# A change to a kernel

A Trainium2 kernel in raw Bass. Each change is traced through the code before it is run; then its result is given, and at the end why.

## The inputs

From the reference program:

~~~python
kernel_name = 'mk_decoder_preln_d1_seqx_r4_8a4c88'
~~~

The reference program's inputs, by name, type and shape:

~~~text
x: float32 [4, 1024, 256]
ctx_1024: float32 [4, 154, 256]
L0_attn_W_in: float32 [256, 1024]
L0_attn_conv_w: float32 [512, 4]
L0_attn_conv_b: float32 [512]
L0_attn_W_x: float32 [512, 32]
L0_attn_W_dt: float32 [512, 512]
L0_attn_b_dt: float32 [512]
L0_attn_A_log: float32 [512, 16]
L0_attn_D: float32 [512]
L0_attn_W_out: float32 [512, 256]
L0_xattn_hW: float32 [256, 256]
L0_xattn_hb: float32 [256]
L0_xattn_cW: float32 [256, 256]
L0_xattn_cb: float32 [256]
L0_xattn_qW: float32 [256, 256]
L0_xattn_qb: float32 [256]
L0_xattn_kW: float32 [256, 256]
L0_xattn_kb: float32 [256]
L0_xattn_vW: float32 [256, 256]
L0_xattn_vb: float32 [256]
L0_xattn_oW: float32 [256, 256]
L0_xattn_ob: float32 [256]
L0_ffn_norm_weight: float32 [256]
L0_ffn_gate_weight: bfloat16 [8, 256]
L0_ffn_gate_bias: bfloat16 [8]
L0_ffn_mlp1_weight: bfloat16 [8, 512, 256]
L0_ffn_mlp1_bias: bfloat16 [8, 512]
L0_ffn_mlp2_weight: bfloat16 [8, 256, 256]
L0_ffn_mlp2_bias: bfloat16 [8, 256]
~~~

## The kernel

This version passes the check below. Parts that the changes do not touch are left out, as marked.

~~~python
from contextlib import ExitStack
import concourse.bass as bass
from concourse import mybir
F32 = mybir.dt.float32
BF16 = mybir.dt.bfloat16
U32 = mybir.dt.uint32
ACT = mybir.ActivationFunctionType
ALU = mybir.AluOpType
AX_X = mybir.AxisListType.X
P = 128
HALF = 512
EPS = 1e-5
# ... lines 13 to 15 left out
def decoder_layer(nc, t, out):
    B, S, D = t["x"].shape
    DI = t["W_dt"].shape[0]
    N = t["A_log"].shape[1]
    KTAPS = t["conv_w"].shape[1]
    PAD = KTAPS - 1
    E = t["gate_wT"].shape[1]
    I = t["mlp2_wT"].shape[1]
    LK = t["ctxT"].shape[1] // B
    DK, CT, TT = D // P, DI // P, S // P
    NH = S // HALF
    TH = TT // NH
    KEYS = LK // 2
# ... lines 29 to 38 left out
    with ExitStack() as ctx:
# ... lines 40 to 56 left out
        norm_w = sb("norm_w", [P, D])
# ... lines 58 to 64 left out
        minus_half = sb("minus_half", [P, TT])
        iota = sb("iota", [P, 1, E])
        shift = sb("shift", [P, 3])
        xt = sb("xt", [P, TT, D])
        xnT = sb("xnT", [P, DK, S])
# ... lines 70 to 76 left out
        xn_a = stage[:, :, D:2 * D]
        xn_c = stage[:, :, 0:D]
        xc16 = sb("xc16", [P, TT, D], BF16)
# ... lines 80 to 83 left out
        ve = sb("ve", [P, TT])
        rstd = sb("rstd", [P, TT])
        ssq = sb("ssq", [P, TT])
        mx = sb("mx", [P, TT])
        negm = sb("negm", [P, TT])
        rsum = sb("rsum", [P, TT])
# ... lines 90 to 99 left out
        TANH_AT = 8192
        NORM_AT = TANH_AT - 8 * TT
        stats = work[:, NORM_AT:NORM_AT + 6 * TT].rearrange("p (a n) -> p a n", n=6)
        mv = work[:, NORM_AT + 6 * TT:TANH_AT].rearrange("p (a n) -> p a n", n=2)
        assert 6912 + S <= NORM_AT
        tanh = work[:, TANH_AT:TANH_AT + 2 * S].rearrange("p (r t) -> p r t", r=2)
        xcT = dt[:, 0:DK, :]
        probs = work[:, 0:TT * LK].rearrange("p (a k) -> p a k", a=TT)
        probsT = work[:, 2048:4096].rearrange("p (k t) -> p k t", k=2)
        square = work[:, 4096:5120].bitcast(BF16).rearrange("p (a d) -> p a d", a=TT)
        nf = work[:, 5120:6144].bitcast(BF16).rearrange("p (a d) -> p a d", a=TT)
# ... lines 111 to 148 left out
        ps = ctx.enter_context(nc.psum_tensor("ps", [P, 8, HALF], F32))
# ... lines 150 to 163 left out
        x_in = [sem("x_in0"), sem("x_in1")]
# ... lines 165 to 174 left out
        ve_ready = [sem(f"ve_ready{n}") for n in range(4)]
        rstd_ready = [sem(f"rstd_ready{n}") for n in range(4)]
        xn_a_ready = sem("xn_a_ready")
        xn_c_ready = sem("xn_c_ready")
        mm_ready = sem("mm_ready")
        act_freed = sem("act_freed")
        dve_freed = sem("dve_freed")
# ... lines 182 to 203 left out
        mix_taken = sem("mix_taken")
        out_ready = sem("out_ready")
        gate_tanh = sem("gate_tanh")
        gated = [sem("gated_low"), sem("gated_high")]
        negm_ready = sem("negm_ready")
        exp_probs = sem("exp_probs")
        probs_ready = sem("probs_ready")
        x16_ready = sem("x16_ready")
        ssq_ready = sem("ssq_ready")
        nf_ready = sem("nf_ready")
        gap_ready = sem("gap_ready")
        gap_exp = sem("gap_exp")
# ... lines 216 to 249 stand in the diff
                return ps[:, self.banks[self.jobs.index(job)], :]
            def wait_mm(self, eng, job):
                eng.wait_ge(mm_ready, self.before[0] + self.jobs.index(job) + 1)
            def wait_taken(self, eng, job):
                by_dve = job in self.taken[1]
                eng.wait_ge(dve_freed if by_dve else act_freed,
                            self.before[1 + by_dve] + self.taken[by_dve].index(job) + 1)
            def wait_bank(self, eng, job):
                i = self.jobs.index(job)
                same = [n for n in range(i) if self.banks[n] == self.banks[i]]
                if same:
                    self.wait_taken(eng, self.jobs[same[-1]])
            def wait_all_taken(self, eng):
                for by_dve, freed in enumerate((act_freed, dve_freed)):
                    if self.taken[by_dve]:
                        self.wait_taken(eng, self.taken[by_dve][-1])
# ... lines 266 to 316 left out
        def _(sp):
# ... lines 318 to 328 left out
            for dst, name in ((w_x, "W_x"), (w_dt, "W_dt"), (w_out, "W_out")):
                sp.dma_start(dst[:, :, :], t[name].rearrange("(k p) n -> p k n", p=P)).then_inc(w_early, 16)
# ... lines 331 to 340 left out
            sp.dma_start(norm_w[:, :], t["norm_w"].partition_broadcast(P)).then_inc(w_late, 16)
# ... lines 342 to 344 left out
            sp.dma_start(vod.rearrange("(b p) f -> p b f", p=KEYS),
                         vo_all.rearrange("p (b f) -> p b f", b=B)).then_inc(fold_stored, 16)
# ... lines 347 to 349 left out
            def phases(ph):
                r, b = ph.c_row, ph.a_row
                if r is not None and b is not None:
                    ph.wait_mm(sp, ("Y", CT - 1, NH - 1))
                    sp.sem_inc(passed, 1)
                    load_x(b, xn_a, x_in)
                if r is not None:
                    ph.wait_taken(sp, ("V", TT - 1, 0))
                    sp.dma_start(x2d[bass.ds(r * S, S), :].rearrange("(a p) d -> p a d", p=P),
                                 xt[:, :, :]).then_inc(x2_stored, 16)
                if b is not None:
# ... lines 361 to 364 left out
                    sp.dma_start(rows[0:1, 0:LK], k_rowd[bass.ds(b, 1), :]).then_inc(kv_loaded, 16)
                    ph.wait_taken(sp, ("B", 0, NH - 1))
                    sp.dma_start(bd[bass.ds(b * N, N), :], bc_sb[0:N, :]).then_inc(b_stored, 16)
                if r is not None:
                    wait_apart(sp, x2_stored, r * 16 + 16)
                    wait_apart(sp, x16_ready, r * TT + TT)
                    if b is not None:
                        load_x(b, xt, [xt_loaded, xt_loaded])
                    ph.wait_taken(sp, ("CT", 0, NH - 1))
# ... lines 374 to 377 left out
            def loop(b, bp):
# ... lines 379 to 389 left out
                for hf in range(2):
                    with sp.Fori(0, ITS) as it:
                        for par in range(2):
# ... lines 393 to 399 left out
                            if bp is not None:
                                wait_apart(sp, aw_ready, state(bp, hf, it, par) * 2 + 2)
                                sp.dma_start(wbc[:, par:par + 1, :],
                                             combd[bass.ds(bp * E + it * 2 + par, 1),
                                                   hf * HALF:(hf + 1) * HALF].partition_broadcast(P)
# ... lines 405 to 411 left out
            sp.wait_ge(out_stored, B * 2 * 16 + STORE_CREDIT)
        @block.gpsimd
        def _(pool):
            pool.sem_inc(dbu_ready, DBU_CREDIT)
            pool.sem_inc(aw_ready, AW_CREDIT)
            for i, value in enumerate((-LIMIT, ALPHA / 2 * LIMIT, 2 * LIMIT)):
                pool.memset(shift[:, i:i + 1], value).then_inc(shift_set, 1)
            pool.memset(ident[:, :], 0.0).then_inc(consts, 1)
            pool.memset(ones, 1.0).then_inc(consts, 1)
            pool.memset(minus_half[:, :], -0.5).then_inc(consts, 1)
            pool.iota(iota[:, 0, :], [[1, E]], base=0, channel_multiplier=0,
                      allow_small_or_imprecise_dtypes=True).then_inc(consts, 1)
            pool.wait_ge(consts, 1)
            pool.affine_select(out=ident[:, :], in_=ident[:, :], compare_op=ALU.not_equal, fill=1.0, base=0,
# ... lines 426 to 434 stand in the diff
                    for c in halves:
                        for d in range(CT // 2):
                            ph.wait_taken(pool, ("Y", d, c))
                            cols = slice(c * HALF, (c + 1) * HALF)
# ... lines 439 to 455 stand in the diff
                        ph.wait_taken(pool, job)
                        cols = slice(c * HALF, (c + 1) * HALF)
                        pool.tensor_tensor(dtu[:, d, cols], dt[:, d, cols], xc[:, d, cols],
                                           ALU.mult).then_inc(dtu_ready, 1)
            def loop(b, bp):
                def weigh(hf, it, par, c):
                    s = unit(bp, hf, it, par, c)
# ... lines 463 to 466 left out
                    pool.tensor_tensor(ex_a[:, c, :], ex_l[:, c, :], wbc[:, 1 - par, :],
                                       ALU.mult).then_inc(aw_ready, 1)
                def body(hf, it, par, c, first):
                    if b is not None:
                        pool.wait_ge(b_loaded[c], state(b, hf, it, par) * 16 + 16)
                        pool.wait_ge(dtu_ready, b * CT * NH + CT * NH)
                        for d in range(CT):
                            pool.wait_ge(scan_done, unit(b, hf, it, par, c) * CT + d + 1)
                            pool.tensor_tensor(dbu[:, d, :], dtu[:, d, c * HALF:(c + 1) * HALF],
                                               b_bc[:, c, :], ALU.mult).then_inc(dbu_ready, 1)
# ... lines 477 to 488 left out
        def _(act):
            act.sem_inc(g_ready, 1)
            act.sem_inc(l_ready, 1)
            for dst, name in ((qwT, "qWT"), (cwT, "cWT"), (kwT, "kWT"), (vwT, "vWT"), (owT, "oWT")):
                act.dma_start(dst, t[name].rearrange("(k p) f -> p k f", p=P)).then_inc(w_fold, 16)
# ... lines 494 to 501 left out
            def scale_weights():
                act.wait_ge(w_early, 4 * 16)
                act.activation(a_neg[:, :], a_log, ACT.Exp).then_inc(act_scaled, 1)
                act.wait_ge(act_scaled, 1)
                act.activation(a_neg[:, :], a_neg[:, :], ACT.Copy, scale=-1.0).then_inc(act_scaled, 1)
                act.activation(w_out[:, :, :], w_out[:, :, :], ACT.Copy, scale=0.5).then_inc(act_scaled, 1)
            def keep_folded(first, last_one):
                act.wait_ge(w_fold, (FOLD_LOADS + 1) * 16)
                for i in range(first, min(last_one, len(fold_jobs))):
# ... lines 511 to 517 left out
                    elif what in "ckv":
                        dst = {"c": cT, "k": kT, "v": vT}[what]
                        last = act.activation(dst[:, k, keys], bank[:, 0:KCH], ACT.Identity,
                                              bias=fbias[:, 1 + "ckv".index(what), k:k + 1])
                    elif what == "KQ":
                        last = act.activation(kq_all[:, c * (B // 2):(c + 1) * (B // 2), k, :],
                                              bank[:, 0:KCH].rearrange("p (b f) -> p b f", b=B // 2), ACT.Copy)
                    elif what == "KROW":
                        last = act.activation(k_row[:, keys], bank[0:1, 0:KCH], ACT.Copy)
                    elif what == "WQO":
                        last = act.activation(w_qo[:, k, :], bank[:, 0:D], ACT.Copy)
                    elif what == "OROW":
                        last = act.activation(o_row[0:1, :], bank[0:1, 0:D], ACT.Copy)
                    else:
                        last = act.activation(vo_all[:, k * D:(k + 1) * D], bank[0:KEYS, 0:D], ACT.Copy)
                    last.then_inc(fold_kept, 1)
            def phases(ph):
                r, b = ph.c_row, ph.a_row
                def conv_in(d):
                    for c in halves:
                        ph.wait_mm(act, ("X", d, c))
                        act.activation(xp[:, d % 2, PAD + c * HALF:PAD + (c + 1) * HALF],
                                       ph.bank(("X", d, c)), ACT.Copy).then_inc(act_freed, 1)
                def silu_tanh(d):
                    act.wait_ge(conv_done, b * CT * KTAPS + (d + 1) * KTAPS)
                    act.activation(tanh[:, d % 2, :], xc[:, d, :], ACT.Tanh).then_inc(tanh_done, 1)
                def soft_exps(batch):
                    for i in batch:
                        act.wait_ge(cap_ready, b * CT * NH + i + 1)
                        act.activation(soft[:, i, :], soft[:, i, :], ACT.Exp).then_inc(soft_exp, 1)
                def soft_logs(batch):
# ... lines 549 to 586 stand in the diff
                            keep_folded((d - 2) * 8, (d - 1) * 8)
                        silu_tanh(d)
                    if r is None:
                        keep_folded(16, len(fold_jobs))
                        scale_weights()
                        act.wait_ge(fold_stored, 3 * 16)
                    for c in halves:
                        ph.wait_mm(act, ("B", 0, c))
                        act.activation(bc_sb[:, c * HALF:(c + 1) * HALF], ph.bank(("B", 0, c))[0:2 * N, :], ACT.Copy
                                       ).then_inc(act_freed, 1)
                if r is not None:
                    for a in range(TT):
                        act.wait_ge(x16_ready, r * TT + a + 1)
                        act.activation(square[:, a, :], xc16[:, a, :], ACT.Square, accum_out=ssq[:, a:a + 1]
                                       ).then_inc(ssq_ready, 1)
# ... lines 602 to 608 stand in the diff
                                       ).then_inc(act_freed, 1)
                if b is not None:
                    soft_exps(range(2, 3))
                if r is not None:
                    act.wait_ge(gap_ready, r + 1)
                    act.activation(tw[:, 1, :], tw[:, 0, :], ACT.Exp).then_inc(gap_exp, 1)
                if b is not None:
                    soft_exps(range(3, 5))
                if r is not None:
                    for c in halves:
                        ph.wait_mm(act, ("CT", 0, c))
                        act.activation(rows[32:32 + E, c * HALF:(c + 1) * HALF], ph.bank(("CT", 0, c))[0:E, :],
                                       ACT.Copy).then_inc(act_freed, 1)
                if b is not None:
                    soft_exps(range(5, BATCH))
                    soft_logs(range(BATCH))
                    soft_exps(range(BATCH, CT * NH))
                    soft_logs(range(BATCH, CT * NH))
                ph.wait_all_taken(act)
            def loop(b, bp):
# ... lines 629 to 631 left out
                def body(hf, it, par, c):
                    def decay(d):
                        wait_apart(act, scan_done, unit(b, hf, it, par, c) * CT + d + 3)
                        act.activation(ps[:, d % 2, :], dt[:, d, c * HALF:(c + 1) * HALF], ACT.Exp,
                                       scale=a_neg[:, bass.ds(it * 2 + (d * N + hf * (N // 2) + par), 1)]
                                       ).then_inc(exp_ready, 1)
                    def gate_in():
                        wait_apart(act, a_ready, s - 1 + A_CREDIT)
                        wait_apart(act, p1_ready, s * 2 + 1)
                        act.activation(ex_g[:, c, :], ps[:, 4, :], ACT.Relu, scale=-1.0,
                                       bias=bias1[:, bass.ds(col, 1)]).then_inc(g_ready, 1)
                    def linear_in():
                        wait_apart(act, aw_ready, s - 1 + AW_CREDIT)
                        wait_apart(act, p1_ready, s * 2 + 2)
                        act.activation(ex_l[:, c, :], ps[:, 5, :], ACT.Relu, scale=-1.0,
                                       bias=bias1[:, bass.ds(col + 2, 1)]).then_inc(l_ready, 1)
                    def gate_tanh_():
                        wait_apart(act, g_ready, s + 2)
                        act.activation(ex_t[:, c, :], ex_g[:, c, :], ACT.Tanh, scale=-ALPHA / 2,
                                       bias=shift[:, 1:2]).then_inc(t_ready, 1)
# ... lines 652 to 655 left out
                    def linear():
                        wait_apart(act, l_ready, s + 2)
                        act.activation(ex_l[:, c, :], ex_l[:, c, :], ACT.Relu, scale=-1.0,
                                       bias=shift[:, 2:3]).then_inc(lin_ready, 1)
# ... lines 660 to 675 left out
                            step()
                for hf in range(2):
                    with act.Fori(0, ITS) as it:
                        for par in range(2):
                            for c in halves:
                                body(hf, it, par, c)
            over_rows(act, phases, loop)
# ... lines 683 to 689 stand in the diff
                links[kind] += 1
                ins.then_inc(chain[kind], 1)
                wait_apart(dve, chain[kind], row * per_row + n)
            dve.sem_inc(scan_done, SCAN_CREDIT)
# ... lines 694 to 712 stand in the diff
                r, b = ph.c_row, ph.a_row
                def convolve(d):
                    ph.wait_mm(dve, ("X", d, NH - 1))
                    ph.wait_taken(dve, ("X", d, NH - 1))
                    if d == 0:
                        dve.wait_ge(pad_ready, b + 1)
                    v, base = xc[:, d, :], b * CT * KTAPS + d * KTAPS
                    dve.tensor_scalar(v, xp[:, d % 2, 0:S], conv_w[:, d, 0:1], chan[:, 0, d:d + 1],
                                      ALU.mult, ALU.add).then_inc(conv_done, 1)
                    for k in range(1, KTAPS):
                        dve.wait_ge(conv_done, base + k)
                        dve.scalar_tensor_tensor(v, xp[:, d % 2, k:k + S], conv_w[:, d, k:k + 1], v,
                                                 ALU.mult, ALU.add).then_inc(conv_done, 1)
                def silu(d):
                    dve.wait_ge(tanh_done, b * CT + d + 1)
                    dve.scalar_tensor_tensor(xc[:, d, :], tanh[:, d % 2, :], 1.0, xc[:, d, :],
                                             ALU.add, ALU.mult).then_inc(xc_ready, 1)
                def cap(i):
                    ph.wait_mm(dve, steps[i])
                    dve.tensor_scalar(soft[:, i, :], ph.bank(steps[i]), chan[:, 1, i // NH:i // NH + 1], STEP_CAP,
                                      ALU.add, ALU.min).then_inc(cap_ready, 1)
                def step(i):
                    _, d, c = steps[i]
                    dve.wait_ge(soft_ready, b * CT * NH + i + 1)
# ... lines 737 to 753 stand in the diff
                        for d in range(CT // 2, CT):
                            ph.wait_taken(dve, ("Y", d, c))
# ... lines 756 to 771 stand in the diff
                        dve.tensor_scalar(conv_w[:, :, :], conv_w[:, :, :], 0.5, None, ALU.mult
                                          ).then_inc(dve_scaled, 1)
                        dve.tensor_scalar(chan[:, 0, :], chan[:, 0, :], 0.5, None, ALU.mult).then_inc(dve_scaled, 1)
                        dve.wait_ge(dve_scaled, 2)
                    for d in (0, 1):
                        convolve(d)
# ... lines 778 to 792 stand in the diff
                        link(ph, "c", dve.reciprocal(rinv[:, tiles], rsum[:, tiles]))
                        for a in range(TT)[tiles]:
                            dve.tensor_scalar(probs[:, a, :], probs[:, a, :], rinv[:, a:a + 1], None, ALU.mult
                                              ).then_inc(probs_ready, 1)
                if b is not None:
                    for d in (2, 3):
                        convolve(d)
# ... lines 800 to 812 stand in the diff
                        dve.tensor_scalar(w2[:, :], w2_raw, -0.5, None, ALU.mult).then_inc(dve_scaled, 1)
                        dve.tensor_copy(bias2[32:32 + E, :], bias2_raw[32:32 + E, :]).then_inc(dve_scaled, 1)
                        dve.tensor_scalar(bias1[:, :], bias1_raw[:, :], -1.0, LIMIT, ALU.mult, ALU.add
                                          ).then_inc(dve_scaled, 1)
                        dve.wait_ge(dve_scaled, 5)
                        dve.wait_ge(fold_stored, 3 * 16)
                    ph.wait_mm(dve, ("C", 0, 0))
                    dve.tensor_copy(c_tok[:, :, :],
# ... lines 821 to 832 stand in the diff
                if r is not None:
                    route(ph)
                if b is not None:
                    for i in range(3, BATCH):
                        cap(i)
                    for i in range(CT * NH):
                        if BATCH <= i + 2 < CT * NH:
                            cap(i + 2)
                        step(i)
                    for job in steps[BATCH:]:
                        _, d, c = job
                        ph.wait_taken(dve, job)
                        dve.tensor_tensor(dtu[:, d, c * HALF:(c + 1) * HALF], dt[:, d, c * HALF:(c + 1) * HALF],
                                          xc[:, d, c * HALF:(c + 1) * HALF], ALU.mult).then_inc(dtu_ready, 1)
                    wait_apart(dve, y_zeroed, b + 1)
            def route(ph):
                r = ph.c_row
                ph.wait_mm(dve, ("G", 0, 0))
                dve.tensor_tensor(lg16[:, :, :], ph.bank(("G", 0, 0))[:, 0:TT * E].rearrange("p (a e) -> p a e", e=E),
                                  gate_b[:, :, :].broadcast_to([P, TT, E]), ALU.add).then_inc(dve_freed, 1)
                ph.wait_taken(dve, ("G", 0, 0))
                link(ph, "c", dve.tensor_copy(lg[:, :, :], lg16[:, :, :]))
                for a in range(TT):
                    ins = dve.max(m8[:, a, :], lg[:, a, :])
                link(ph, "c", ins)
                dve.tensor_tensor(tw[:, 0, :], m8[:, :, 1], m8[:, :, 0], ALU.subtract).then_inc(gap_ready, 1)
                for a in range(TT):
                    ins = dve.max_index(i8[:, a, :], m8[:, a, :], lg[:, a, :])
                link(ph, "c", ins)
                link(ph, "c", dve.tensor_copy(i8f[:, :, :], i8[:, :, :]))
                for n in range(2):
                    ins = dve.tensor_tensor(eq[:, n, :, :], iota[:, :, :].broadcast_to([P, TT, E]),
# ... lines 865 to 870 left out
                for n in range(2):
                    ins = dve.tensor_tensor(eq[:, n, :, :], eq[:, n, :, :],
# ... lines 873 to 875 left out
                dve.tensor_tensor(comb[:, :, :], eq[:, 0, :, :], eq[:, 1, :, :], ALU.add).then_inc(comb_ready, 1)
            def loop(b, bp):
                def accumulate(hf, it, par, c, a):
# ... lines 879 to 881 left out
                    dve.wait_ge(hT_ready, u * TH + a + 1)
                    dve.scalar_tensor_tensor(stage[:, ta, :], ps[:, 2 + a % 2, :], c_tok[:, ta, bass.ds(n, 1)],
                                             stage[:, ta, :], ALU.mult, ALU.add).then_inc(hT_used, 1)
                def finalize(hf, part):
# ... lines 886 to 892 left out
                    elif part == 1:
                        dve.tensor_copy(mix[:, last_half], ps[:, 7, :]).then_inc(mix_taken, 1)
                    elif part == 2:
                        dve.wait_ge(mix_taken, bp * 2 + hf + 2)
                        dve.tensor_tensor(mix[:, :], mix[:, :], flat16, ALU.add).then_inc(mix_added, 1)
# ... lines 898 to 903 left out
                def body(hf, it, par, c, first):
# ... lines 905 to 908 left out
                    for d in range(CT):
                        if b is not None:
# ... lines 911 to 913 left out
                            dve.tensor_tensor_scan(h[:, c, d, :], ps[:, d % 2, :], dbu[:, d, :], start,
                                                   ALU.mult, ALU.add).then_inc(scan_done, 1)
                        if bp is not None and d == CT - 1:
# ... lines 917 to 924 left out
                            dve.scalar_tensor_tensor(ex_t[:, c, :], ex_t[:, c, :], 1.0, ex_g[:, c, :],
                                                     ALU.add, ALU.mult).then_inc(u_ready, 1)
# ... lines 927 to 930 left out
                    if bp is not None:
                        wait_apart(dve, lin_ready, s + 1)
                        dve.wait_ge(u_ready, s + 1)
                        dve.scalar_tensor_tensor(ex_l[:, c, :], ex_l[:, c, :],
                                                 1.0 - LIMIT if b is not None else 1.0 + LIMIT, ex_t[:, c, :],
                                                 ALU.add, ALU.mult).then_inc(a_ready, 1)
# ... lines 937 to 951 left out
        def _(pe):
            pe.sem_inc(p2_ready, P2_CREDIT)
            def fold(ph):
                pe.wait_ge(w_fold, (FOLD_LOADS + 1) * 16)
                pe.wait_ge(consts, 6)
                for i, (what, k, c) in enumerate(fold_jobs):
                    bank = ps[:, (FOLD_BANK + i) % 8, :]
                    cols = slice(k * P, (k + 1) * P)
# ... lines 960 to 964 left out
                    if i < 8:
                        ph.wait_taken(pe, ph.jobs[FOLD_BANK + i - 8])
                    if need:
                        pe.wait_ge(fold_kept, need)
                    pairs = {"WQH": lambda: [(qwT[:, q, cols], hwb[:, q, :]) for q in range(DK)],
# ... lines 970 to 976 left out
                             "VO": lambda: [(vT[:, q, k * KEYS:(k + 1) * KEYS], owT[:, q, :]) for q in range(DK)]
                                   + [(ones[0:1, 0:KEYS], o_row[0:1, :])]}[what]()
                    for n, (left, right) in enumerate(pairs):
                        dst = bank[0:left.shape[1], 0:right.shape[1]]
                        mm = pe.matmul(dst, left, right, start=(n == 0), stop=(n == len(pairs) - 1))
                    mm.then_inc(fold_ready, 1)
            def product(bank, pairs):
                for n, (left, right) in enumerate(pairs):
                    mm = pe.matmul(bank, left, right, start=(n == 0), stop=(n == len(pairs) - 1))
                return mm
            def transposes(ph, job, src, idn):
                _, k, c = job
                ph.wait_bank(pe, job)
                for a in range(TH):
                    mm = pe.transpose(ph.bank(job)[:, a * P:(a + 1) * P], src[:, c * TH + a, k * P:(k + 1) * P],
                                      idn[:, :])
                mm.then_inc(mm_ready, 1)
            def phases(ph):
                r, b = ph.c_row, ph.a_row
                if r is None:
                    pe.wait_ge(consts, 6)
                for job in ph.jobs:
                    {"Z": job_z, "Y": job_y, "O": job_o, "T": job_t, "X": job_x, "T2": job_t2, "Q": job_q,
                     "PT": job_pt, "V": job_v, "B": job_b, "C": job_c, "S": job_s, "N": job_n, "G": job_g,
                     "CT": job_ct}[job[0]](ph, r, b, job)
# ... lines 1002 to 1015 stand in the diff
                ph.wait_bank(pe, job)
                if a == 0:
                    pe.wait_ge(act_scaled, 3)
                for count in gated:
                    pe.wait_ge(count, r * CT + (a // TH + 1) * (CT // 2))
                product(ph.bank(job)[:, 0:D], [(xc[:, d, a * P:(a + 1) * P], w_out[:, d, :])
                                               for d in range(CT)]).then_inc(mm_ready, 1)
            def job_t(ph, r, b, job):
                pe.wait_ge(xn_a_ready, b * TT + (job[2] + 1) * TH)
                transposes(ph, job, xn_a, ident)
            def job_x(ph, r, b, job):
                _, d, c = job
# ... lines 1028 to 1030 left out
                ph.wait_taken(pe, ("T", DK - 1, c))
                product(ph.bank(job), [(w_in[:, k, d * P:(d + 1) * P], xnT[:, k, c * HALF:(c + 1) * HALF])
                                       for k in range(DK)]).then_inc(mm_ready, 1)
            def job_t2(ph, r, b, job):
                pe.wait_ge(xn_c_ready, r * TT + (job[2] + 1) * TH)
                transposes(ph, job, xn_c, ident)
            def job_q(ph, r, b, job):
# ... lines 1038 to 1040 left out
                ph.wait_taken(pe, ("T2", DK - 1, a // TH))
                dst = ph.bank(job)[:, 0:LK]
                for k in range(DK):
                    pe.matmul(dst, xcT[:, k, a * P:(a + 1) * P], kq[:, k, :], start=(k == 0), stop=False)
                pe.matmul(dst, ones[0:1, :], rows[0:1, 0:LK], start=False, stop=True).then_inc(mm_ready, 1)
            def job_pt(ph, r, b, job):
                _, k, c = job
                pe.wait_ge(probs_ready, r * TT + (c + 1) * TH)
# ... lines 1049 to 1053 left out
            def job_v(ph, r, b, job):
                a = job[1]
                ph.wait_bank(pe, job)
                ph.wait_taken(pe, ("PT", 1, a // TH))
                tok = slice(a * P, (a + 1) * P)
                dst = ph.bank(job)[:, 0:D]
# ... lines 1060 to 1075 left out
            def job_c(ph, r, b, job):
                ph.wait_bank(pe, job)
                ph.wait_taken(pe, ("B", 0, NH - 1))
# ... lines 1079 to 1083 left out
            def job_s(ph, r, b, job):
                _, d, c = job
# ... lines 1086 to 1088 left out
            def job_n(ph, r, b, job):
                _, k, c = job
                pe.wait_ge(nf_ready, r * TT + (c + 1) * TH)
# ... lines 1092 to 1097 left out
            def job_g(ph, r, b, job):
                pe.wait_ge(w_late, 7 * 16)
                ph.wait_bank(pe, job)
                ph.wait_taken(pe, ("N", DK - 1, NH - 1))
# ... lines 1102 to 1112 left out
            def loop(b, bp):
                if bp is not None:
                    pe.wait_ge(dve_scaled, 5)
                def transpose_states(u, c, tiles):
                    for a in tiles:
                        pe.wait_ge(hT_used, u * TH + a + 1)
# ... lines 1119 to 1122 left out
                def bias_product(hf):
                    pe.wait_ge(mix_taken, bp * 2 + hf + 1)
# ... lines 1125 to 1135 left out
                def body(hf, it, par, c, first):
                    if bp is not None:
                        s = unit(bp, hf, it, par, c)
                        wcol = (it * 2 + par) * (DK * 2 * I) + c * P
                        for g, taken in ((0, g_ready), (1, l_ready)):
                            pe.wait_ge(taken, s + 1)
# ... lines 1142 to 1174 left out
    E, I2, D = v[ffn + "mlp1_weight"].shape
# ... lines 1176 to 1198 left out
~~~

## The check

Each version is built for the chip and then run in the instruction-level simulator with its race detector on. The run must end, and the outputs must be finite and agree with the reference within bounds. A version can fail by a data race, a semaphore race, a deadlock, NaN or inf, wrong values, a read of memory that it has not written, or a refusal by the build. The simulator fills memory that was never written with NaN and refuses most reads of bytes that still belong to an earlier tile. The race detector takes semaphore waits and drains, with what follows from them, as order. Queue order serves between TensorE's matmuls and transposes, except in the row-tile case below; on another engine it does not order a compute instruction's write after an earlier compute instruction's read, whatever the distance. It also counts as data races, when nothing orders them, two engines on one PSUM bank and 32-partition quadrant, reads included; two matmuls from different row tiles of one tiling mode into one bank and quadrant; and two Pool instructions in which different Q7 cores both read or both write the same 16 partitions, the cores being counted from each operand's start partition. A wait on an engine's compute instruction covers its earlier compute instructions. Most reads of SBUF or PSUM bytes last written under another tensor's name are refused, padding included.

## Change 1, to the kernel above

~~~diff
--- before.py
+++ after.py
@@ -216,34 +216,39 @@
         comb_ready = sem("comb_ready")
         mix_added = sem("mix_added")
         halves = range(NH)
-        by_half = [(k, c) for c in halves for k in range(DK)]
         def x_jobs(tiles):
             return [("X", d, c) for d in tiles for c in halves]
         steps = [("S", i // NH, i % NH) for i in range(CT * NH)]
         BATCH = CT * NH - 3
-        all_jobs = ([("Z", d, c) for c in halves for d in range(CT)] +
-                    [("Y", d, c) for c in halves for d in range(CT)] +
-                    [("O", a, 0) for a in range(TT)] +
-                    [("T", k, c) for k, c in by_half] + x_jobs((0, 1)) +
-                    [("T2", k, c) for k, c in by_half] + x_jobs((2, 3)) +
-                    [("Q", a, 0) for a in range(TT)] +
-                    [("PT", k, c) for k, c in by_half] +
-                    [("V", a, 0) for a in range(TT)] +
-                    [("B", 0, c) for c in halves] + [("C", 0, 0)] + steps[0:2] +
-                    [("N", k, c) for k, c in by_half] + steps[2:3] + [("G", 0, 0)] + steps[3:5] +
-                    [("CT", 0, c) for c in halves] + steps[5:])
+        def tiles_of(kind, c):
+            if kind in ("O", "Q", "V"):
+                return [(kind, c * TH + a, 0) for a in range(TH)]
+            return [(kind, k, c) for k in range(CT if kind in ("Z", "Y") else DK)]
+        def both(kind):
+            return tiles_of(kind, 0) + tiles_of(kind, 1)
+        head = [job for c in halves for kind in ("Z", "Y") for job in tiles_of(kind, c)] + both("O")
+        tail = ([("B", 0, c) for c in halves] + [("C", 0, 0)] + steps[0:2] + both("N") + steps[2:3] +
+                [("G", 0, 0)] + steps[3:5] + [("CT", 0, c) for c in halves] + steps[5:])
+        all_jobs = (head + both("T") + x_jobs((0, 1)) + both("T2") + x_jobs((2, 3)) + both("Q") + both("PT") +
+                    both("V") + tail)
+        alone_jobs = (head + [job for c in halves for kind in ("T2", "Q") for job in tiles_of(kind, c)] +
+                      [job for c in halves for kind in ("PT", "V") for job in tiles_of(kind, c)] + tail)
         late_banks = {**{job: i for i, job in enumerate(steps[0:6])}, steps[6]: 7, steps[7]: 6,
-                      **{("N", k, c): 6 + k for k, c in by_half}, ("G", 0, 0): 6, ("CT", 0, 0): 7, ("CT", 0, 1): 6}
+                      **{("N", k, c): 6 + k for c in halves for k in range(DK)}, ("G", 0, 0): 6, ("CT", 0, 0): 7, ("CT", 0, 1): 6}
         kinds_a = ("T", "X", "B", "C", "S")
-        act_kinds = (("T",), ("X", 0), ("X", 1), ("T2",), ("X", 2), ("X", 3), ("Q",), ("PT",), ("B",), ("N",), ("CT",))
-        dve_kinds = (("Z",), ("Y",), ("O",), ("V",), ("C",), ("G",), ("S",))
+        act_late = both("PT") + [("B", 0, c) for c in halves] + both("N") + [("CT", 0, c) for c in halves]
+        act_order = both("T") + x_jobs((0, 1)) + both("T2") + x_jobs((2, 3)) + both("Q") + act_late
+        act_alone = [job for c in halves for kind in ("T2", "Q") for job in tiles_of(kind, c)] + act_late
+        dve_order = ([job for c in halves for kind in ("Z", "Y") for job in tiles_of(kind, c)] + both("O") +
+                     both("V") + [("C", 0, 0), ("G", 0, 0)] + steps)
         class Phase:
             def __init__(self, c_row, a_row, with_c, with_a, before):
                 self.c_row, self.a_row, self.before = c_row, a_row, before
-                self.jobs = [j for j in all_jobs if (with_a if j[0] in kinds_a else with_c)]
+                self.jobs = [j for j in (all_jobs if with_a else alone_jobs)
+                             if (with_a if j[0] in kinds_a else with_c)]
                 self.banks = [late_banks.get(j, i % 8) for i, j in enumerate(self.jobs)]
-                self.taken = [[j for kind in kinds for j in self.jobs if j[0:len(kind)] == kind]
-                              for kinds in (act_kinds, dve_kinds)]
+                self.taken = [[j for j in order if j in self.jobs]
+                              for order in (act_order if with_a else act_alone, dve_order)]
             def total(self):
                 return [len(self.jobs), len(self.taken[0]), len(self.taken[1])]
             def bank(self, job):
@@ -426,9 +431,11 @@
                                pattern=[[-1, P]], channel_multiplier=1).then_inc(consts, 1)
             pool.wait_ge(consts, 5)
             pool.tensor_copy(ident16[:, :], ident[:, :]).then_inc(consts, 1)
-            def norm_scale(n, row):
-                pool.wait_ge(ve_ready[n], row + 1)
-                pool.tensor_tensor(rstd[:, :], ve[:, :], minus_half[:, :], ALU.pow).then_inc(rstd_ready[n], 1)
+            def norm_scale(n, row, c):
+                tiles = slice(c * TH, (c + 1) * TH)
+                pool.wait_ge(ve_ready[n], row * NH + c + 1)
+                pool.tensor_tensor(rstd[:, tiles], ve[:, tiles], minus_half[:, tiles], ALU.pow
+                                   ).then_inc(rstd_ready[n], 1)
             def phases(ph):
                 r, b = ph.c_row, ph.a_row
                 if r is not None:
@@ -439,17 +446,20 @@
                             pool.tensor_tensor(xc[:, d, cols], xc[:, d, cols], dt[:, d, cols],
                                                ALU.mult).then_inc(gated[0], 1)
                 if b is not None:
-                    norm_scale(0, b)
+                    for c in halves:
+                        norm_scale(0, b, c)
                     pool.memset(xp[:, :, 0:PAD], 0.0).then_inc(pad_ready, 1)
                 if r is not None:
-                    norm_scale(1, r)
+                    for c in halves:
+                        norm_scale(1, r, c)
                 if b is not None:
                     ph.wait_mm(pool, ("T2" if r is not None else "T", DK - 1, NH - 1))
                     pool.sem_inc(passed, 1)
                     pool.memset(stage[:, :, :], 0.0).then_inc(y_zeroed, 1)
                 if r is not None:
-                    norm_scale(2, r)
-                    norm_scale(3, r)
+                    for n in (2, 3):
+                        for c in halves:
+                            norm_scale(n, r, c)
                 if b is not None:
                     for job in steps[0:BATCH]:
                         _, d, c = job
@@ -549,38 +559,48 @@
                     for i in batch:
                         act.wait_ge(soft_exp, b * CT * NH + i + 1)
                         act.activation(soft[:, i, :], soft[:, i, :], ACT.Ln, bias=1.0).then_inc(soft_ready, 1)
-                if r is not None:
-                    for i, (_, d, c) in enumerate(ph.jobs[0:CT * NH]):
-                        job = ("Z", d, c)
+                def keep_normed(kind, dst, c):
+                    for job in tiles_of(kind, c):
                         ph.wait_mm(act, job)
-                        act.activation(dt[:, d, c * HALF:(c + 1) * HALF], ph.bank(job), ACT.Tanh, scale=0.5
-                                       ).then_inc(gate_tanh, 1)
-                if b is not None:
-                    for k, c in by_half:
-                        ph.wait_mm(act, ("T", k, c))
-                        act.activation(xnT[:, k, c * HALF:(c + 1) * HALF], ph.bank(("T", k, c)), ACT.Copy
+                        act.activation(dst[:, job[1], c * HALF:(c + 1) * HALF], ph.bank(job), ACT.Copy
                                        ).then_inc(act_freed, 1)
+                def score_exps(c):
+                    act.wait_ge(negm_ready, r * NH + c + 1)
+                    for job in tiles_of("Q", c):
+                        a = job[1]
+                        act.activation(probs[:, a, :], ph.bank(job)[:, 0:LK], ACT.Exp,
+                                       scale=float(D) ** -0.5, bias=negm[:, a:a + 1], accum_out=rsum[:, a:a + 1]
+                                       ).then_inc(act_freed, 1)
+                if r is not None:
+                    for c in halves:
+                        for job in tiles_of("Z", c):
+                            d = job[1]
+                            ph.wait_mm(act, job)
+                            act.activation(dt[:, d, c * HALF:(c + 1) * HALF], ph.bank(job), ACT.Tanh, scale=0.5
+                                           ).then_inc(gate_tanh, 1)
+                if b is not None:
+                    for c in halves:
+                        keep_normed("T", xnT, c)
                     conv_in(0)
                     conv_in(1)
                 if r is not None:
-                    for k, c in by_half:
-                        ph.wait_mm(act, ("T2", k, c))
-                        act.activation(xcT[:, k, c * HALF:(c + 1) * HALF], ph.bank(("T2", k, c)), ACT.Copy
-                                       ).then_inc(act_freed, 1)
+                    for c in halves:
+                        keep_normed("T2", xcT, c)
+                        if b is None:
+                            score_exps(c)
                 if b is not None:
                     for d in (0, 1):
                         silu_tanh(d)
                         conv_in(d + 2)
                 if r is not None:
-                    for a in range(TT):
-                        act.wait_ge(negm_ready, r * NH + a // TH + 1)
-                        act.activation(probs[:, a, :], ph.bank(("Q", a, 0))[:, 0:LK], ACT.Exp,
-                                       scale=float(D) ** -0.5, bias=negm[:, a:a + 1], accum_out=rsum[:, a:a + 1]
-                                       ).then_inc(act_freed, 1)
-                    for k, c in by_half:
-                        ph.wait_mm(act, ("PT", k, c))
-                        act.activation(probsT[0:KEYS, k, c * HALF:(c + 1) * HALF],
-                                       ph.bank(("PT", k, c))[0:KEYS, :], ACT.Copy).then_inc(act_freed, 1)
+                    if b is not None:
+                        for c in halves:
+                            score_exps(c)
+                    for c in halves:
+                        for job in tiles_of("PT", c):
+                            ph.wait_mm(act, job)
+                            act.activation(probsT[0:KEYS, job[1], c * HALF:(c + 1) * HALF],
+                                           ph.bank(job)[0:KEYS, :], ACT.Copy).then_inc(act_freed, 1)
                 if b is not None:
                     for d in (2, 3):
                         if r is None:
@@ -602,7 +622,7 @@
                 if b is not None:
                     soft_exps(range(2))
                 if r is not None:
-                    for k, c in by_half:
+                    for _, k, c in both("N"):
                         ph.wait_mm(act, ("N", k, c))
                         act.activation(nfT[:, k, c * HALF:(c + 1) * HALF],
                                        ph.bank(("N", k, c)).bitcast(BF16)[:, 0:HALF], ACT.Copy
@@ -683,7 +703,7 @@
         @block.vector
         def _(dve):
             links = {"a": 0, "c": 0}
-            LINKS_A, LINKS_C = 2, 17
+            LINKS_A, LINKS_C = 4, 21
             def link(ph, kind, ins):
                 row, per_row = (ph.a_row, LINKS_A) if kind == "a" else (ph.c_row, LINKS_C)
                 n = links[kind] % per_row + 1
@@ -694,19 +714,22 @@
             dve.sem_inc(hT_used, HT_CREDIT)
             dve.sem_inc(a_ready, A_CREDIT)
             dve.sem_inc(mix_taken, 1)
-            def norm(ph, n, src, dst, done):
+            def norm_stats(ph, n, src, c):
                 kind, row = ("a", ph.a_row) if n == 0 else ("c", ph.c_row)
-                for a in range(TT):
-                    if n == 0 and a % TH == 0:
-                        dve.wait_ge(x_in[a // TH], row * 16 + 16)
+                tiles = range(c * TH, (c + 1) * TH)
+                if n == 0:
+                    dve.wait_ge(x_in[c], row * 16 + 16)
+                for a in tiles:
                     ins = dve.bn_stats(stats[:, a, :], src[:, a, :])
                 link(ph, kind, ins)
-                for a in range(TT):
+                for a in tiles:
                     ins = dve.bn_aggr(mv[:, a, :], stats[:, a, :])
                 link(ph, kind, ins)
-                dve.tensor_scalar(ve[:, :], mv[:, :, 1], EPS, None, ALU.add).then_inc(ve_ready[n], 1)
-                dve.wait_ge(rstd_ready[n], row + 1)
-                for a in range(TT):
+                dve.tensor_scalar(ve[:, c * TH:(c + 1) * TH], mv[:, c * TH:(c + 1) * TH, 1], EPS, None, ALU.add
+                                  ).then_inc(ve_ready[n], 1)
+            def norm_apply(ph, n, src, dst, done, c):
+                dve.wait_ge(rstd_ready[n], (ph.a_row if n == 0 else ph.c_row) * NH + c + 1)
+                for a in range(c * TH, (c + 1) * TH):
                     dve.tensor_scalar(dst[:, a, :], src[:, a, :], mv[:, a, 0:1], rstd[:, a:a + 1],
                                       ALU.subtract, ALU.mult).then_inc(done, 1)
             def phases(ph):
@@ -737,17 +760,40 @@
                     dve.scalar_tensor_tensor(dt[:, d, c * HALF:(c + 1) * HALF], ph.bank(steps[i]),
                                              chan[:, 1, d:d + 1], soft[:, i, :],
                                              ALU.add, ALU.max).then_inc(dve_freed, 1)
-                if r is not None:
-                    for c in halves:
+                def add_to_stream(kind, c):
+                    for job in tiles_of(kind, c):
+                        a = job[1]
+                        ph.wait_mm(dve, job)
+                        dve.tensor_tensor(xt[:, a, :], xt[:, a, :], ph.bank(job)[:, 0:D], ALU.add
+                                          ).then_inc(dve_freed, 1)
+                    ph.wait_taken(dve, tiles_of(kind, c)[-1])
+                def score_max(c):
+                    tiles = slice(c * TH, (c + 1) * TH)
+                    for job in tiles_of("Q", c):
+                        ph.wait_mm(dve, job)
+                        ins = dve.reduce_max(mx[:, job[1]:job[1] + 1], ph.bank(job)[:, 0:LK], AX_X)
+                    link(ph, "c", ins)
+                    dve.tensor_scalar(negm[:, tiles], mx[:, tiles], -(float(D) ** -0.5), None, ALU.mult
+                                      ).then_inc(negm_ready, 1)
+                def mean_square(c):
+                    tiles = slice(c * TH, (c + 1) * TH)
+                    dve.wait_ge(ssq_ready, r * TT + (c + 1) * TH)
+                    dve.tensor_scalar(ve[:, tiles], ssq[:, tiles], 1.0 / D, EPS, ALU.mult, ALU.add
+                                      ).then_inc(ve_ready[3], 1)
+                def expert_input(c):
+                    dve.wait_ge(rstd_ready[3], r * NH + c + 1)
+                    for a in range(c * TH, (c + 1) * TH):
+                        dve.scalar_tensor_tensor(nf[:, a, :], xc16[:, a, :], rstd[:, a:a + 1], norm_w[:, :],
+                                                 ALU.mult, ALU.mult).then_inc(nf_ready, 1)
+                if r is not None:
+                    for c in halves:
+                        cols = slice(c * HALF, (c + 1) * HALF)
                         for d in range(CT):
-                            cols = slice(c * HALF, (c + 1) * HALF)
                             dve.wait_ge(gate_tanh, r * CT * NH + c * CT + d + 1)
                             dve.scalar_tensor_tensor(dt[:, d, cols], dt[:, d, cols], 1.0, ph.bank(("Z", d, c)),
                                                      ALU.add, ALU.mult).then_inc(dve_freed, 1)
-                    for c in halves:
                         for d in range(CT):
                             job = ("Y", d, c)
-                            cols = slice(c * HALF, (c + 1) * HALF)
                             ph.wait_mm(dve, job)
                             dve.scalar_tensor_tensor(xc[:, d, cols], xc[:, d, cols], chan[:, 2, d:d + 1],
                                                      ph.bank(job), ALU.mult, ALU.add).then_inc(dve_freed, 1)
@@ -756,16 +802,20 @@
                             dve.tensor_tensor(xc[:, d, cols], xc[:, d, cols], dt[:, d, cols],
                                               ALU.mult).then_inc(gated[1], 1)
                 if b is not None:
-                    norm(ph, 0, xn_a, xn_a, xn_a_ready)
+                    for c in halves:
+                        norm_stats(ph, 0, xn_a, c)
+                    for c in halves:
+                        norm_apply(ph, 0, xn_a, xn_a, xn_a_ready, c)
                 if r is not None:
                     dve.wait_ge(xt_loaded, r * 32 + 32)
-                    for a in range(TT):
-                        job = ("O", a, 0)
-                        ph.wait_mm(dve, job)
-                        dve.tensor_tensor(xt[:, a, :], xt[:, a, :], ph.bank(job)[:, 0:D], ALU.add
-                                          ).then_inc(dve_freed, 1)
-                    ph.wait_taken(dve, ("O", TT - 1, 0))
-                    norm(ph, 1, xt, xn_c, xn_c_ready)
+                    add_to_stream("O", 0)
+                    norm_stats(ph, 1, xt, 0)
+                    add_to_stream("O", 1)
+                    norm_apply(ph, 1, xt, xn_c, xn_c_ready, 0)
+                    norm_stats(ph, 1, xt, 1)
+                    if b is None:
+                        score_max(0)
+                    norm_apply(ph, 1, xt, xn_c, xn_c_ready, 1)
                 if b is not None:
                     if r is None:
                         dve.wait_ge(w_first, 5 * 16)
@@ -778,15 +828,8 @@
                     for d in (0, 1):
                         silu(d)
                 if r is not None:
-                    for c in halves:
-                        tiles = slice(c * TH, (c + 1) * TH)
-                        for a in range(TT)[tiles]:
-                            job = ("Q", a, 0)
-                            ph.wait_mm(dve, job)
-                            ins = dve.reduce_max(mx[:, a:a + 1], ph.bank(job)[:, 0:LK], AX_X)
-                        link(ph, "c", ins)
-                        dve.tensor_scalar(negm[:, tiles], mx[:, tiles], -(float(D) ** -0.5), None, ALU.mult
-                                          ).then_inc(negm_ready, 1)
+                    for c in halves if b is not None else (1,):
+                        score_max(c)
                     for c in halves:
                         tiles = slice(c * TH, (c + 1) * TH)
                         ph.wait_taken(dve, ("Q", c * TH + TH - 1, 0))
@@ -800,13 +843,13 @@
                     for d in (2, 3):
                         silu(d)
                 if r is not None:
-                    for a in range(TT):
-                        job = ("V", a, 0)
-                        ph.wait_mm(dve, job)
-                        dve.tensor_tensor(xt[:, a, :], xt[:, a, :], ph.bank(job)[:, 0:D], ALU.add
-                                          ).then_inc(dve_freed, 1)
-                    ph.wait_taken(dve, ("V", TT - 1, 0))
-                    norm(ph, 2, xt, xc16, x16_ready)
+                    add_to_stream("V", 0)
+                    norm_stats(ph, 2, xt, 0)
+                    add_to_stream("V", 1)
+                    norm_apply(ph, 2, xt, xc16, x16_ready, 0)
+                    norm_stats(ph, 2, xt, 1)
+                    norm_apply(ph, 2, xt, xc16, x16_ready, 1)
+                    mean_square(0)
                 if b is not None:
                     if r is None:
                         dve.wait_ge(w_late, 7 * 16)
@@ -821,12 +864,9 @@
                                     ph.bank(("C", 0, 0)).rearrange("p (a n) -> p a n", n=2 * N)[:, 0:TT, N:2 * N]
                                     ).then_inc(dve_freed, 1)
                 if r is not None:
-                    dve.wait_ge(ssq_ready, r * TT + TT)
-                    dve.tensor_scalar(ve[:, :], ssq[:, :], 1.0 / D, EPS, ALU.mult, ALU.add).then_inc(ve_ready[3], 1)
-                    dve.wait_ge(rstd_ready[3], r + 1)
-                    for a in range(TT):
-                        dve.scalar_tensor_tensor(nf[:, a, :], xc16[:, a, :], rstd[:, a:a + 1], norm_w[:, :],
-                                                 ALU.mult, ALU.mult).then_inc(nf_ready, 1)
+                    mean_square(1)
+                    for c in halves:
+                        expert_input(c)
                 if b is not None:
                     for i in range(3):
                         cap(i)
@@ -1002,14 +1042,14 @@
                 ph.wait_all_taken(pe)
             def job_z(ph, r, b, job):
                 _, d, c = job
+                ph.wait_bank(pe, job)
                 if (d, c) == (2, 0):
                     pe.wait_ge(hT_used, unit(r, 1, ITS - 1, 1, 1) * TH + TH + HT_CREDIT)
-                if (d, c) == (2, 1):
-                    pe.wait_ge(mix_taken, r * 2 + 1)
                 product(ph.bank(job), [(w_in[:, k, DI + d * P:DI + (d + 1) * P], xnT[:, k, c * HALF:(c + 1) * HALF])
                                        for k in range(DK)]).then_inc(mm_ready, 1)
             def job_y(ph, r, b, job):
-                _, d, c = job
+                if job == ("Y", 2, 0):
+                    pe.wait_ge(mix_taken, r * 2 + 1)
                 transposes(ph, job, stage, ident)
             def job_o(ph, r, b, job):
                 a = job[1]
~~~

### Trace

**Step 1. Hunks in order.**
- Job tables: `head` becomes Z half 0, Y half 0, Z half 1, Y half 1, O. `alone_jobs` interleaves T2/Q and PT/V by half. `act_order`, `act_alone` and `dve_order` replace the kind lists. This touches PSUM bank numbers and `act_freed`/`dve_freed` indices.
- Pool `norm_scale`: per half; `ve`, `rstd`, `ve_ready`, `rstd_ready` at two counts a row.
- ACT: helpers `keep_normed` and `score_exps`; with no a row, scores run per half. N loop respelled.
- DVE: `LINKS_A` 4, `LINKS_C` 21; `norm` split into `norm_stats` and `norm_apply`; Z and Y interleaved; O, V, score maximum, mean square and expert input per half.
- PE: `job_z` gains `wait_bank`; the `mix_taken` wait moves to ("Y", 2, 0).

Shapes implied by the slices: TT = 8, TH = 4, CT = 4, DK = 2, NH = 2.

**Step 2. Banks of the head.** Z(d,0) has indices 0–3, banks 0–3; Y(d,0) banks 4–7; Z(d,1) indices 8–11, banks 0–3; Y(d,1) banks 4–7; O(a) bank a. Is each reuse held? Z(0,1) calls `ph.wait_bank(pe, job)`, finds Z(0,0) and waits for its DVE take. That take waited for `gate_tanh`, so ACT's read of the bank is behind it too. Y(0,1) waits for Y(0,0) inside `transposes`; O(0) waits for Z(0,1), O(4) for Y(0,1).

First uses: banks 2 and 3 still come after the `hT_used` wait at (2,0). Bank 6 was Z(2,1) at index 6 and is now Y(2,0), also index 6, with `pe.wait_ge(mix_taken, r * 2 + 1)` before its transposes; bank 7 is next. Banks 4 and 5 were Z(0,1) and Z(1,1), now Y(0,0) and Y(1,0), at the same indices after the same `hT_used` wait.

Does Y read an unfinished `stage`? The wait at Z(2,0) is for the last unit's last accumulate, and Y(0,0) follows it on the PE. No.

**Step 3. Counts in the head.** DVE executes Z(0..3,0), Y(0..3,0), Z(0..3,1), Y(0..3,1); `dve_order` lists exactly that, so Pool's wait for Y(d,0) is index 4+d, met by Y(d,0) itself. `gate_tanh` goes c outer, d inner, and the DVE waits for `c * CT + d + 1`: same order. `gated` rises by 2 per half on each engine, matching `job_o`.

Can it deadlock? PE reaches Z(0,1) with Y(·,0) already issued; DVE needs Z(·,0) with ACT's tanh, then Y(·,0), all earlier on PE. DVE's wait on its own Y takes precedes Z(·,1) but needs nothing later. It drains.

**Step 4. Load into `xn_a`.** SP waits for Y(CT−1, NH−1), still the last Y, so the overwrite of `stage` follows all Y reads. `norm_stats(0, c)` waits for `x_in[c]`, that half's own load.

**Step 5. DVE writes after reads in the norms.** Queue order does not cover these. `mv` half 0 is read by `norm_apply` of n = 0 and rewritten by `bn_aggr` of n = 1. Between them `add_to_stream("O", 0)` ends with `ph.wait_taken(dve, tiles_of(kind, c)[-1])`, a wait on a later DVE instruction, which covers the earlier reads. Half 1 of `mv` is covered by the same wait. For n = 2, `add_to_stream("V", 0)` does it for both halves. `stats` reads end in `link`. `xt` half 0, read by `norm_apply` of n = 1, is written by V's add only after the `rinv` links.

**Step 6. `ve` and `rstd` against Pool.** `ve` half 0 for n = 1 is written after DVE waited for `rstd_ready[0]` at row·2+2, so Pool has read it. For n = 2 both waits on `rstd_ready[1]` precede; `mean_square(0)` follows `norm_apply(2, …, 1)`, which waited for `rstd_ready[2]` at 2. The other way, Pool overwrites `rstd` only after a `ve_ready` increment from a DVE instruction later than the previous `norm_apply` of that half; for n = 3 half 1 too. Row 0 waits for 1, 2; row 1 for 3, 4: two increments a row for each n.

**Step 7. Link counts.** The a chain: two halves by two links is 4. The c chain: the former norms gave 4 of 17, now 8, hence 21. Score maxima still give 2 in either phase kind, since `halves if b is not None else (1,)` complements the early `score_max(0)`. Constants agree.

**Step 8. Phase with no a row.** Indices: T2 half 0 at 24–25 (banks 0, 1); Q(0..3) banks 2–5; T2 half 1 banks 6, 7; Q(4..7) banks 0–3; PT half 0 banks 4, 5; V(0..3) banks 6, 7, 0, 1; PT half 1 banks 2, 3; V(4..7) banks 4–7. N uses 6 and 7, whose previous users are V.

ACT does T2 half 0, Q half 0, T2 half 1, Q half 1, PT: `act_alone` agrees. Does DVE block at `score_max(0)`? It needs Q(0..3), which need `xcT` from ACT and `xn_c_ready` at 4, given by `norm_apply(…, 0)` just before. ACT's `score_exps(0)` waits for `negm_ready` at 1, from that same `score_max(0)`. T2 half 1 needs the later apply, which needs only Pool. No cycle. Q(4) in bank 0 waits for T2(0,0)'s take; Q(6) in bank 2 waits for ACT's exponential of Q(0), which is behind DVE's maximum through `negm_ready`.

`xcT` aliases `dt`: could half 0 be written while gating still reads `dt`? `norm_apply(1, …, 0)` stands after `add_to_stream("O", 1)`, which needs every O and thus every `gated` count. Closed.

**Step 9. Phase with both rows.** `mean_square(0)` now precedes the C wait on DVE. It needs ACT's squares, which follow ACT's B copies. B(0,0) is index 60, bank 4, whose previous user V(0) is already taken. The unseen lines of `job_b` cannot need a later DVE instruction: in the old order DVE waited for C, itself behind B, directly after the norm. C needs the B copies, which precede the squares on ACT. Pool runs n = 3 half 0, then half 1 after C, as DVE issues them.

Pool's memset of `stage` still waits for the last T2. `square` can start earlier, but `x16_ready` half 0 follows all V products, so `probsT` has been read. What else shares those bytes in unseen lines cannot be checked.

**Step 10. Operands and names.** The half slices of `ve`, `mv` and `rstd` are SBUF operands of the same kinds as before; all were written before read. `by_half` is gone from every printed use; omitted lines cannot be checked.

**Step 11. Forecast.** No fault was found. The riskiest access is PE's earlier reuse of banks 0–3 by Z(d,1), closed by `ph.wait_bank(pe, job)`; next is the early T2 write into `dt`, closed by the placement of `add_to_stream("O", 1)`. The version is expected to pass.

Verdict before the run: it passes the check (chance of passing: 87 in 100).

### Result

The version passed the check.

## Why change 1 passed

A near version failed with a data race:

~~~text
PsumBankConflict: PSUM bank conflict (core 0): PE WRITE(ps) and the earlier Activation READ(ps) both use PSUM bank 0, partitions 0-31, and nothing orders them: the earlier instruction is Activation instruction #212 and engine PE is only synchronized with Activation instructions through #211.
Prior Instruction I-2260 : ACT Activation wait:S[mm_ready]>=R[Activation_tmp_2257] out=[dt.float32@dt_set:[[4096, 128], [1, 512]]] in=[dt.float32@ps_set:[[4096, 128], [1, 512]], 0, 0.5, 0] func=ActivationFunctionType.Tanh  update:S[gate_tanh]++1
[cut]
~~~

From that version to this one:

~~~diff
--- before.py
+++ after.py
@@ -1043,4 +1043,5 @@
             def job_z(ph, r, b, job):
                 _, d, c = job
+                ph.wait_bank(pe, job)
                 if (d, c) == (2, 0):
                     pe.wait_ge(hT_used, unit(r, 1, ITS - 1, 1, 1) * TH + TH + HT_CREDIT)
~~~

The order of `head` makes Z(d,1) reuse banks 0–3. In the kernel before the change the eight Z jobs sat at indices 0–7, one bank each, and the first reuse was by Y, whose `transposes` calls `ph.wait_bank(pe, job)`; `job_z` needed no such wait. Now Z(0,0) is index 0 and Z(0,1) index 8, both bank 0.

The added `ph.wait_bank(pe, job)` in `job_z` closes this. For Z(0,1) it waits on `dve_freed` for DVE's take of Z(0,0), and that take follows `dve.wait_ge(gate_tanh, ...)`, so ACT's read is ordered too.

The near version differs only by that line. Its message names a PE write against I-2260, an ACT Tanh reading PSUM that increments `gate_tanh`, on bank 0, partitions 0-31, with PE synchronized only through #211, one short of #212. The writing instruction is not named; it is likely Z(0,1)'s first matmul.

The rule is in the message and the PSUM page: two engines on one bank and quadrant need an order. The page adds that the chip does not arbitrate but raises `PSUM_COLLISION`; that version on a chip is not run.

The trace in hindsight. Step 2 decided it: Z(0,1) calls `wait_bank`, and DVE's take has ACT's read behind it. Recounted and correct: banks of the head, 4 and 21 links, B(0,0) at index 60 in bank 4, the no-a-row banks. Step 9 has one false implication: after saying `probsT` has been read it asks "What else shares those bytes"; `square` is `work[:, 4096:5120]` and `probsT` is `work[:, 2048:4096]`, so they share none. Steps 9 and 10 rested partly on left-out lines: the body of `job_b`, other users of the `square` bytes, remaining uses of `by_half`. The pass settles the first two for the simulator only.

To carry over. When a reorder of PSUM jobs changes the index-to-bank map, recount which job now reuses which bank, and check that each such job's issuer waits for the previous user's last reader, on every engine that reads the bank.
